# A change to a kernel

A Trainium2 kernel in raw Bass. Each change is traced through the code before it is run; then its result is given, and at the end why.

## The inputs

From the reference program:

~~~python
kernel_name = 'mk_perceiver_d2_seqx_r8_5d47d2'
~~~

The reference program's inputs, by name, type and shape:

~~~text
x: float32 [2, 128, 256]
ctx_2048: float32 [2, 2048, 256]
itok_BxS_0_1023: int32 [2, 128]
L0_xattn_W_kvc: float32 [256, 64]
L0_xattn_W_dq: float32 [256, 96]
L0_xattn_W_uq: float32 [96, 2048]
L0_xattn_W_qr: float32 [96, 1024]
L0_xattn_W_uk: float32 [64, 2048]
L0_xattn_W_kr: float32 [64, 64]
L0_xattn_W_uv: float32 [64, 2048]
L0_xattn_W_o: float32 [2048, 256]
L0_attn_W_in: float32 [1024, 256]
L0_attn_conv_w: float32 [512, 4]
L0_attn_conv_b: float32 [512]
L0_attn_W_x: float32 [160, 512]
L0_attn_W_dt: float32 [512, 128]
L0_attn_b_dt: float32 [512]
L0_attn_A_log: float32 [512, 16]
L0_attn_Dp: float32 [512]
L0_attn_W_out: float32 [256, 512]
L0_ffn_W1: float32 [1024, 256]
L0_ffn_W2: float32 [256, 1024]
L1_xattn_Wq: float32 [256, 256]
L1_xattn_bq: float32 [256]
L1_xattn_Wkv: float32 [256, 512]
L1_xattn_bkv: float32 [512]
L1_xattn_Wp: float32 [256, 256]
L1_xattn_bp: float32 [256]
L1_attn_weight_qkv: float32 [768, 256]
L1_attn_weight_out: float32 [256, 256]
L1_ffn_router_weight: float32 [8, 256]
L1_ffn_sh_gate: float32 [1024, 256]
L1_ffn_sh_up: float32 [1024, 256]
L1_ffn_sh_down: float32 [256, 1024]
L1_ffn_r_gate: float32 [128, 256]
L1_ffn_r_up: float32 [128, 256]
L1_ffn_r_down: float32 [256, 128]
~~~

## The kernel

This version passes the check below. Parts that the changes do not touch are left out, as marked.

~~~python
from contextlib import ExitStack
import concourse.bass as bass
from concourse import mybir
ALU = mybir.AluOpType
ACT = mybir.ActivationFunctionType
AX = mybir.AxisListType
F32 = mybir.dt.float32
BF16 = mybir.dt.bfloat16
F16 = mybir.dt.float16
U8 = mybir.dt.uint8
I32 = mybir.dt.int32
P = 128
B, L, D = 2, 128, 256
T = B * L
CH = D // P
NKEY = 2048
KEYS = B * NKEY
# ... lines 18 to 20 left out
H = 16
HD, KVC, QC, R = 128, 64, 96, 64
LOOKBACK = 8
WIN = LOOKBACK + 1
GQ = P // H
NG = T // GQ
GB = NG // B
GK = GQ * WIN
GK1 = GK + 1
MLA_SCALE = float((HD + R) ** -0.5)
DI, DS, DC, DR = 512, 16, 4, 128
ET = DI // P
S3 = 3 * 2 * DS
LP = L + DC - 1
FF = 1024
FT = FF // P
HW = D // H
PAIRS = H // 2
CK = 512
CT = CK // P
NC = KEYS // CK
# ... lines 42 to 44 left out
E = 8
CST = 316
W0A = H * QC + H * KVC + D + R
W0Q = CH * QC + CH * 2 * R + H * R
W0B = H * KVC + H * D
W1 = CH * 2 * DI + ET * (DR + S3) + DI + ET * D + ET * (DC + 3 + DS) + CH * 2 * D + D + CH
W2 = CH * FF + FT * D
W3 = 2 * (CH * D + D) + CH * 3 * D + CH * D + 2 * CH * (FF + P) + (FT + 1) * D + CH * E
ARENA = 40400
KT_AT = 25880
VT_AT = KT_AT + KEYS
# ... lines 56 to 62 stand in the diff
    return sum(on_vector(k // 4, k % 4) for k in range(n + 1))
class Chain:
    def __init__(self, engine, semaphore):
        self.engine, self.semaphore, self.n, self.off = engine, semaphore, 0, 0
    def __call__(self, ins):
        self.n += 1
        ins.then_inc(self.semaphore, 1)
        self.engine.wait_ge(self.semaphore, self.off + self.n)
def perceiver_kernel(nc, x_d, seg_d, segrep_d, ctx_d, ctxT_d, rope_d, cst_d, w0a_d, w0q_d, w0b_d, w1_d, w2_d, w3_d, fill_d, out_d):
    with ExitStack() as ctx:
# ... lines 73 to 80 left out
        ident, back = cst[:, 0:128], cst[:, 128:129]
        ones, negdiag, jidx = cst[:, 129:257], cst[:, 257:265], cst[:, 265:274]
        hmask = cst[:, 275:283]
        selector = cst[:, 283:315]
        identb = sb("identb", [P, P], BF16)
        selb = sb("selb", [P, 2 * DS], BF16)
        xres = sb("xres", [P, B, D])
        xn = sb("xn", [P, B, D])
        xnT = sb("xnT", [P, CH, T])
# ... lines 90 to 94 left out
        spare = sb("spare", [P, 1])
        w1 = sb("w1", [P, W1])
        vrow = sb("vrow", [P, PAIRS, KT * 2 * HW], F16)
        arena = sb("arena", [P, ARENA])
        at = [0]
# ... lines 100 to 164 left out
        kvg = take([NG, KVC])
        phase()
        krow = take([B, WIN, 2 * KVC])
        assert at[0] <= W0A
# ... lines 169 to 174 left out
        w_in = part(CH * 2 * DI).rearrange("p (c n) -> p c n", c=CH)
        w_x = part(ET * (DR + S3)).rearrange("p (c n) -> p c n", c=ET)
        w_dt = part(DI)
        w_out = part(ET * D).rearrange("p (c n) -> p c n", c=ET)
        conv_at = taken[0]
        conv_w = part(ET * DC).rearrange("p (t k) -> p t k", t=ET)
        conv_b, b_dt, dskip = part(ET), part(ET), part(ET)
        a_log = part(ET * DS).rearrange("p (t s) -> p t s", t=ET)
# ... lines 183 to 186 left out
        xpad = take([ET, B, LP])
        zT = take([ET * T])
        acc = take([ET, T])
        th = take([ET * T])
        xc = take([ET * T])
        dtT = take([T])
        bcT = take([T], rows=S3)
        delta = take([ET, T])
        u = take([ET, T])
        aneg = take([ET, DS])
        dA = take([2, ET, T])
        dbx = take([2, ET, T])
        hst = take([2, ET * T])
# ... lines 200 to 208 stand in the diff
        kmx = take([CT * H])
        krs = take([CT * H])
        ksc = take([NC * CT * H])
        tq = take([CT * H, HW])
# ... lines 213 to 216 left out
        assert at[0] <= KT_AT
        phase(KT_AT)
        kT = take([CH, KEYS], BF16)
        vT_at = at[0]
        assert vT_at == VT_AT
        vT = take([CH, KEYS])
        vmx = take([CH, NC + 1])
        vsc = sb("vsc", [P, CH])
        vrs = take([CH])
        ksT = take([NC // 2, P])
# ... lines 227 to 233 left out
        assert at[0] <= w2_at
        phase()
        s_sb = [take([KEYS]), arena[:, w2_at:w2_at + KEYS], w1[:, 0:KEYS]]
# ... lines 237 to 248 left out
        w3_at = cx_at
# ... lines 250 to 254 left out
        w3a = at[0] - w3_at
# ... lines 256 to 266 left out
        assert at[0] == vT_at + W3 - w3a
        w3b = arena[:, vT_at:at[0]]
# ... lines 269 to 291 left out
        tz = take([B])
        comb = take([B])
        tg = take([2, T])
        ga = take([2, T])
# ... lines 296 to 303 stand in the diff
        ld_x = sem("ld_x")
        ld_cst = sem("ld_cst")
        ld_segg = sem("ld_segg")
        ld_w0a = [sem(f"ld_w0a{k}") for k in range(2)]
# ... lines 308 to 312 left out
        kc_sb = sem("kc_sb")
        st_kv = sem("st_kv")
        ld_kvg = sem("ld_kvg")
        ld_w1 = sem("ld_w1")
# ... lines 317 to 319 left out
        dbx_ready = sem("dbx_ready")
        hc_made = sem("hc_made")
        ld_b = [sem(f"ld_b{k}") for k in range(4)]
        c_ps = sem("c_ps")
        acc_read = sem("acc_read")
# ... lines 325 to 328 left out
        conv_half = sem("conv_half")
        diag_made = sem("diag_made")
# ... lines 331 to 345 left out
        dt_sb = sem("dt_sb")
        st_bc = sem("st_bc")
        ld_w3a = sem("ld_w3a")
# ... lines 349 to 360 left out
        h_ready = sem("h_ready")
        hc_used = [sem(f"hc_used{k}") for k in range(2)]
        th_done = sem("th_done")
        delta_ready = sem("delta_ready")
# ... lines 365 to 393 left out
        v_sb = sem("v_sb")
        v_ps = sem("v_ps")
        xz = sem("xz")
        xz_sb = sem("xz_sb")
        conv = sem("conv")
        tanh_made = sem("tanh_made")
        z_gate = sem("z_gate")
        aneg_ready = sem("aneg_ready")
        dlin_abs = sem("dlin_abs")
# ... lines 403 to 423 left out
        dve_chain = sem("dve_chain")
# ... lines 425 to 433 left out
        xc_ready = sem("xc_ready")
# ... lines 435 to 445 left out
        ks_scr = dram("ks_scr", (H, KEYS), F32)
        kv_scr = dram("kv_scr", (T, WIN, KVC), F32)
        bc_scr = dram("bc_scr", (DS, 2, T), F32)
# ... lines 449 to 455 stand in the diff
            sp.dma_start(xres[:, :, :], x_d).then_inc(ld_x, 16)
            sp.dma_start(cst[:, :], cst_d).then_inc(ld_cst, 16)
            sp.dma_start(seg_i[:, :], seg_d).then_inc(ld_seg, 16)
            sp.dma_start(w0a[:, 0:HALF_A], w0a_d[:, 0:HALF_A]).then_inc(ld_w0a[0], 16)
            sp.dma_start(w0q[:, :], w0q_d).then_inc(ld_w0q, 16)
            sp.dma_start(w0a[:, HALF_A:W0A], w0a_d[:, HALF_A:W0A]).then_inc(ld_w0a[1], 16)
            sp.dma_start(segg_i[:, :], segrep_d).then_inc(ld_segg, 16)
            sp.wait_ge(got_rope[1], 16)
            columns_d = ctxT_d.rearrange("p (c k) -> p c k", c=CH)
            for b in range(B):
# ... lines 466 to 485 stand in the diff
            sp.wait_ge(ksT_sb, 1)
            for a in range(2 * CT):
                sp.dma_start(ks_scr.rearrange("h (j a p) -> a h j p", a=2 * CT, p=P)[a], ksT[a * H:(a + 1) * H, :, :])\
                  .then_inc(st_ks, 16)
            sp.wait_ge(st_ks, 16 * 2 * CT)
            def head_scales(h):
                sp.dma_start(ksb[h % 2], ks_scr[h:h + 1, :].partition_broadcast(P).rearrange("p o k -> p (o k)"))\
                  .then_inc(ld_ks[h % 2], 16)
            head_scales(0)
            sp.wait_ge(vq_ready, 4)
            sp.dma_start(w3b, w3_d[:, w3a:W3]).then_inc(ld_w3b, 16)
            sp.wait_ge(vr_tr, 8)
            head_scales(1)
            for h in range(2, H):
                sp.wait_ge(s_read, 8 * (h - 2) + 8)
                head_scales(h)
            for b in range(B):
                sp.wait_ge(y_ready, b + 1)
                sp.dma_start(out_d[:, b, :], xres[:, b, :]).then_inc(st_out, 16)
            sp.wait_ge(st_out, 16 * B)
        @block.gpsimd
        def _(pool):
            pool.memset(spare[:, :], 0.0).then_inc(half, 1)
# ... lines 509 to 520 left out
            for b in range(B):
                pool.indirect_dma_start(rrow[:, b, :], None, rope_d, bass.IndirectOffsetOnAxis(ap=idx[:, B + b:B + b + 1], axis=0))\
                    .then_inc(got_rope[b], 16)
# ... lines 524 to 538 stand in the diff
            pool.wait_ge(bk3_part, 1)
            pool.tensor_tensor(rest3[0:S3, :], b_k[0:S3, :], bk3[0:S3, :], ALU.subtract).then_inc(bk3_part, 1)
            pool.wait_ge(bk3_part, 2)
            pool.tensor_copy(bk3[2 * DS:4 * DS, :], rest3[2 * DS:4 * DS, :]).then_inc(bk3_ready, 1)
            pool.tensor_copy(bk3[4 * DS:S3, :], rest3[4 * DS:S3, :]).then_inc(bk3_part, 1)
            pool.wait_ge(bk3_part, 3)
            pool.tensor_tensor(rest3[4 * DS:S3, :], rest3[4 * DS:S3, :], bk3[4 * DS:S3, :], ALU.subtract).then_inc(bk3_part, 1)
# ... lines 546 to 555 stand in the diff
                    .then_inc(ksc_made, 1)
# ... lines 557 to 562 stand in the diff
            pool.wait_ge(c3_part, 1)
            pool.tensor_tensor(rest3[0:S3, :], bcT[0:S3, :], c3[0:S3, :], ALU.subtract).then_inc(c3_part, 1)
            pool.wait_ge(c3_part, 2)
            pool.tensor_copy(c3[2 * DS:4 * DS, :], rest3[2 * DS:4 * DS, :]).then_inc(c3_ready, 1)
            pool.tensor_copy(c3[4 * DS:S3, :], rest3[4 * DS:S3, :]).then_inc(c3_part, 1)
            pool.wait_ge(c3_part, 3)
            pool.tensor_tensor(rest3[4 * DS:S3, :], rest3[4 * DS:S3, :], c3[4 * DS:S3, :], ALU.subtract).then_inc(c3_part, 1)
            pool.wait_ge(c3_part, 4)
            pool.tensor_copy(c3[4 * DS:S3, :], rest3[4 * DS:S3, :]).then_inc(c3_ready, 1)
# ... lines 572 to 580 stand in the diff
                pool.wait_ge(hc_made, 2 * i + 2)
                pool.wait_ge(hc_used[1], i + 1)
                pool.tensor_tensor(th[:, :], th[:, :],
                                   hc[:, 1].rearrange("p t n -> p (t n)"), ALU.add).then_inc(hc_used[1], 1)
            pool.wait_ge(delta_ready, 2)
            pool.memset(th[:, :], 0.0).then_inc(hc_used[1], 1)
            pool.wait_ge(u_ready, 1)
            for i in range(NC - 1):
                input_of(i + 1, 0)
                if i + 2 < NC:
                    scales_of(i + 2)
                input_of(i + 1, 1)
                if i not in SUMS_PE:
# ... lines 594 to 599 left out
            def exponent(u):
# ... lines 601 to 605 left out
                pool.tensor_scalar(mx2[:, slot:slot + 1], mx1[:, slot:slot + 1], chunk[3], -1.0, ALU.max, ALU.mult).then_inc(mx_all, 1)
                pool.wait_ge(mx_all, 2 * u + 2)
                pool.tensor_scalar(nb[:, slot:slot + 1], mx2[:, slot:slot + 1], LN255, None, ALU.add).then_inc(nb_ready, 1)
            def query_columns(h):
                pool.tensor_scalar(qz[h // 8][:, h % 8, :], qT2[:, h // 8, :], hmask[:, h % 8:h % 8 + 1], None, ALU.mult)\
# ... lines 611 to 616 left out
            for unit in range(UNITS):
                exponent(unit)
                if unit == 2:
                    pool.wait_ge(ld_w3a, 16)
                    for c in range(CH):
                        pool.tensor_scalar(w_p[:, c, :], w_p[:, c, :], vsc[:, c:c + 1], None, ALU.mult).then_inc(wp_scaled, 1)
                    for b in range(B):
                        pool.tensor_tensor(xres[:, b, :], xres[:, b, :], b_p[:, :], ALU.add).then_inc(wp_scaled, 1)
# ... lines 625 to 631 left out
        def _(act):
# ... lines 633 to 639 left out
            act.activation(identb[:, :], ident, ACT.Copy).then_inc(identb_ready, 1)
            act.activation(selb[:, :], selector, ACT.Copy).then_inc(identb_ready, 1)
# ... lines 642 to 644 left out
            act.activation(w_qall[0:QC, :, KVC:2 * KVC], w_qr[0:QC, :, :], ACT.Copy).then_inc(wq_made, 1)
# ... lines 646 to 648 left out
            act.wait_ge(pe_step, QLAT)
            act.activation(q_cT[0:QC, :], bank(7, 0, T, 0, QC), ACT.Copy).then_inc(qlat_sb, 1)
# ... lines 651 to 653 left out
            act.wait_ge(pe_step, WABS)
# ... lines 655 to 666 left out
            def key_rows(b):
                for n in range(3 * b, 3 * b + 3):
                    act.wait_ge(kpr, n + 1)
                    act.activation(krow[:, b, 3 * (n % 3):3 * (n % 3) + 3, 0:KVC],
                                   bank(6 + n % 2, 0, 3 * P).rearrange("p (j k) -> p j k", j=3)[:, :, 0:KVC], ACT.Copy)\
                       .then_inc(kc_sb, 1)
            def key_cat(b):
                for n in range(3 * b, 3 * b + 3):
                    act.wait_ge(kt_tr, n + 1)
                    act.activation(kcat[:, b, 3 * (n % 3):3 * (n % 3) + 3, :],
                                   bank(2 + n % 2, 0, 3 * P).rearrange("p (j k) -> p j k", j=3), ACT.Copy).then_inc(kt_sb, 1)
# ... lines 678 to 688 left out
            def mean(b, c):
                act.wait_ge(ld_cT, 16 * B * CH)
                keys = vT[:, c, b * NKEY:(b + 1) * NKEY]
                act.activation(keys, keys, ACT.Copy, accum_out=mT[:, CH * b + c:CH * b + c + 1]).then_inc(means, 1)
            key_cat(0)
            key_rows(1)
# ... lines 695 to 702 left out
            def prob_columns(n):
                act.wait_ge(pt_tr, n + 1)
                act.activation(pT[0:GK1, 4 * n:4 * n + 4, :], bank(2 + n % 2, 0, 512, 0, GK1)
                               .rearrange("p (g r) -> p g r", g=4), ACT.Copy).then_inc(pt_sb, 1)
            def latent_columns(n):
                act.wait_ge(pv0, n + 1)
                act.activation(oT.rearrange("k p (g i) -> k g p i", i=GQ)[:, 8 * n:8 * n + 8],
                               bank(4 + n % 2, 0, 512).rearrange("k (g p i) -> k g p i", g=8, p=PAIRS), ACT.Copy).then_inc(ot_sb, 1)
            for n in range(2):
                prob_columns(n)
            act.wait_ge(pe_step, MLAT)
            for b in range(B):
                act.activation(kvg[0:1, b * GB:(b + 1) * GB, :], bank(7, b * KVC, KVC, 0, 1).unsqueeze(1)
                               .broadcast_to([1, GB, KVC]), ACT.Copy, scale=1.0 / NKEY).then_inc(kvm_ready, 1)
            for n in range(2, 4):
                prob_columns(n)
# ... lines 719 to 733 stand in the diff
            def integers(i):
                act.wait_ge(k_scaled, i + 1)
                link(act.activation(tq_f, tq_f, ACT.Identity, bias=cst[:, 274:275]))
                if i:
                    act.wait_ge(kt_ps, i)
                act.activation(kint.rearrange("p t d -> p (t d)"), tq_f, ACT.Identity, bias=cst[:, 315:316]).then_inc(kint_ready, 1)
            def key_columns(i):
                act.wait_ge(kt_ps, i + 1)
                act.activation(kT[:, :, i * CK:(i + 1) * CK], bank(4, 0, 512).bitcast(BF16).rearrange("r (c k) -> r c k", c=CH),
                               ACT.Copy).then_inc(kT_sb, 1)
            integers(0)
# ... lines 745 to 775 stand in the diff
                if i:
                    act.wait_ge(h_ready, 2 * i + s - 1)
                for t in range(ET):
                    ins = act.activation(dA[:, s, t, :].rearrange("p (b l) -> p b l", b=B)[:, :, 1:L],
                                         delta[:, t, :].rearrange("p (b l) -> p b l", b=B)[:, :, 1:L], ACT.Exp,
# ... lines 781 to 803 stand in the diff
                v = vT[:, n // 2, (n % 2) * KEYS // 2:(n % 2 + 1) * KEYS // 2]
                act.activation(v, v, ACT.Identity, bias=cst[:, 274:275], scale=vrs[:, n // 2:n // 2 + 1]).then_inc(v_round, 1)
            act.wait_ge(vsc_ready, 1)
# ... lines 807 to 812 left out
            for n in range(4):
                act.wait_ge(ff_q, n + 1)
                act.activation(aT[:, 2 * n:2 * n + 2, :], hq[:, 2 * n:2 * n + 2, :], ACT.Gelu_apprx_tanh, scale=0.1)\
                   .then_inc(ff_a, 1)
            columns(3, 0)
            act.activation(spare[:, :], spare[:, :], ACT.Exp)
            def value_rows(n):
                m, q = n // 4, n % 4
                act.wait_ge(vr_tr, n + 1)
                act.activation(vrow.rearrange("k p (t n) -> k t p n", n=2 * HW)[:, 8 * q:8 * q + 8, 4 * m:4 * m + 4, :],
                               bank(6 - n % 2, 0, 512).bitcast(BF16).rearrange("k (t p n) -> k t p n", t=8, p=4), ACT.Copy)\
                   .then_inc(vr_sb, 1)
            def query_columns(b):
                act.wait_ge(pe_step, (Q_TR0, Q_TR1)[b])
                act.activation(qT2[:, :, b * L:(b + 1) * L], bank((4, 7)[b], 0, L).bitcast(BF16).rearrange("r (c q) -> r c q", c=CH),
                               ACT.Copy).then_inc(qT_sb, 1)
# ... lines 829 to 836 left out
            def probabilities(u):
# ... lines 838 to 841 left out
                if u < LAST:
                    act.activation(out8[:, :, 0], s_sb[u % 3], ACT.Exp,
                                   bias=nb[:, u % 3:u % 3 + 1], accum_out=zall[:, u:u + 1]).then_inc(p_ready, 1)
                    return
                for k, z in enumerate((zall[:, u:u + 1], zlast[:, 0:1], zlast[:, 1:2])):
                    keys = (slice(0, NKEY), slice(NKEY, NKEY * 3 // 2), slice(NKEY * 3 // 2, KEYS))[k]
                    act.activation(out8[:, keys, 0], s_sb[u % 3][:, keys], ACT.Exp,
                                   bias=nb[:, u % 3:u % 3 + 1], accum_out=z).then_inc(p_ready, 1)
            def columns16(u, c):
# ... lines 851 to 854 left out
                act.activation(ptr[:, c, :].bitcast(F32), bank(4 + n % 3, 0, 512), ACT.Copy).then_inc(ptr_sb[1], 1)
# ... lines 856 to 863 left out
            for b in range(B):
                act.wait_ge(pe_step, (ON_TR0, ON_TR1)[b])
# ... lines 866 to 869 left out
            act.wait_ge(pe_step, VALUE0_MADE)
            act.activation(orow[:, 0, :], bank(5, 0, D), ACT.Copy).then_inc(oa_first, 1)
            act.wait_ge(pe_step, Q_MADE)
            act.activation(q1[:, :], bank(2, 0, D), ACT.Copy, scale=HW ** -0.5).then_inc(q1_sb, 1)
            def self_columns(b):
                act.wait_ge(pe_step, (OA_TR0, OA_TR1)[b])
# ... lines 876 to 878 left out
            act.activation(e2[:, :, :], s2[:, :, :], ACT.Exp).then_inc(e2_ready, 1)
# ... lines 880 to 884 left out
            act.activation(te[:, :, :], te[:, :, :], ACT.Exp).then_inc(te_ready, 1)
# ... lines 886 to 891 left out
        def _(dve):
            link = Chain(dve, dve_chain)
            def normalise(k, arrive=None, apart=False):
# ... lines 895 to 898 left out
                for b in range(B):
# ... lines 900 to 907 left out
                    dve.tensor_scalar(ln_ve[:, b:b + 1], ln_mv[:, b, 1:2], EPS, None, ALU.add).then_inc(ln_var, 1)
# ... lines 909 to 917 left out
            for b in range(B):
                ins = dve.tensor_scalar(idx[:, b:b + 1], base[:, b:b + 1], float(b * NKEY), None, ALU.add)
            ins.then_inc(idx_ready, 1)
# ... lines 921 to 942 left out
            for n in range(6):
# ... lines 944 to 946 left out
                dve.wait_ge(kc_sb, n + 1)
# ... lines 948 to 954 left out
                ins = dve.tensor_tensor(r[:, 1, :, R // 2:R], raw[:, :, 0:R // 2], angles[:, :, R + R // 2:2 * R], ALU.mult)
                ins.then_inc(kr_ps, 1)
                dve.wait_ge(kr_ps, n + 1)
                dve.tensor_tensor(krow[:, b, 3 * f:3 * f + 3, KVC:2 * KVC], r[:, 0], r[:, 1], ALU.add).then_inc(kr_sb, 1)
            def largest_scores(b):
# ... lines 960 to 962 left out
                dve.tensor_tensor(s, s, m.unsqueeze(2).broadcast_to([P, GB, GK1]), ALU.subtract).then_inc(sc_ready, 1)
            def probabilities_of(b):
                s, m = sc[:, b * GB:(b + 1) * GB, :], mx[:, b * GB:(b + 1) * GB]
                dve.wait_ge(sc_exp, b + 1)
                link(dve.tensor_reduce(m, s, AX.X, ALU.add))
                link(dve.reciprocal(m, m))
                dve.tensor_tensor(s, s, m.unsqueeze(2).broadcast_to([P, GB, GK1]), ALU.mult).then_inc(probs, 1)
            for n in range(8):
                dve.wait_ge(scored, n + 1)
                dve.tensor_tensor(sc[:, 4 * n:4 * n + 4, 1:GK1], bank(n % 2, 0, 4 * GK).rearrange("p (g k) -> p g k", g=4),
                                  mask[:, 4 * n:4 * n + 4, 1:GK1], ALU.add).then_inc(sc_ps, 1)
# ... lines 974 to 986 left out
            def scaled_keys(i):
                dve.wait_ge(ksc_made, i + 1)
                link(dve.reciprocal(krs[:, :], ksc[:, i * CT * H:(i + 1) * CT * H]))
                if i:
# ... lines 991 to 1004 stand in the diff
                ins = dve.tensor_tensor(xres[:, b, :], bank(b, 0, D), xres[:, b, :], ALU.add)
                if b == B - 1:
                    ins.then_inc(mla_done, 1)
                    dve.wait_ge(mla_done, 1)
# ... lines 1009 to 1029 stand in the diff
                ins = dve.tensor_scalar(acc[:, t, :], bank(5 + t // 2, (t % 2) * T, T), b_dt[:, t:t + 1], None, ALU.add)
            ins.then_inc(acc_read, 1)
            dve.wait_ge(pe_step, DBC)
            dve.tensor_copy(bcT[0:S3, :], bank(4, T, T, 0, S3)).then_inc(dt_sb, 1)
# ... lines 1034 to 1049 stand in the diff
                    dve.wait_ge(hc_made, 2 * i - 1 + s)
                dve.wait_ge(dA_ready, 2 * i + s + 1)
                dve.wait_ge(dbx_ready, 2 * i + s + 1)
                dve.tensor_tensor_scan(hst[:, s, :], dA[:, s].rearrange("p t n -> p (t n)"),
                                       dbx[:, s].rearrange("p t n -> p (t n)"), 0.0, ALU.mult, ALU.add).then_inc(h_ready, 1)
            def read_out(i, s):
                dve.wait_ge(h_ready, 2 * i + s + 1)
                if i:
                    dve.wait_ge(hc_used[s], i + s)
# ... lines 1059 to 1066 stand in the diff
                    key_maxima(i + 2)
# ... lines 1068 to 1086 stand in the diff
                                               in1=zT[:, n * 512:(n + 1) * 512], op0=ALU.mult, op1=ALU.mult).then_inc(gated, 1)
            def integer_values(n):
                half = slice((n % 2) * KEYS // 2, (n % 2 + 1) * KEYS // 2)
                dve.wait_ge(v_round, n + 1)
                dve.tensor_scalar(vqb[:, n // 2, half], vT[:, n // 2, half], MAGIC, QMAX, ALU.subtract, ALU.min).then_inc(vq_ready, 1)
            integer_values(0)
            def mixed(b):
                dve.wait_ge(added_out, MIX_OUT + b + 1)
                dve.tensor_tensor(xres[:, b, :], bank(2 + b, 0, D), xres[:, b, :], ALU.add).then_inc(res_added, 1)
# ... lines 1096 to 1099 left out
            for n in range(4):
                h2 = hq[:, 2 * n:2 * n + 2, :].rearrange("p m t -> p (m t)")
                dve.wait_ge(ff_h, n + 1)
                link(dve.tensor_scalar(h2, bank(n, 0, 512), 10.0, 32767.0, ALU.mult, ALU.min))
                link(dve.tensor_scalar(h2, h2, -32768.0, MAGIC, ALU.max, ALU.add))
# ... lines 1105 to 1110 left out
            def fed(b):
                dve.wait_ge(added_out, FF_OUT + b + 1)
                dve.tensor_tensor(xres[:, b, :], bank(4 + b, 0, D), xres[:, b, :], ALU.add).then_inc(res_added, 1)
                dve.wait_ge(res_added, B + b + 1)
            normalise(3, fed, apart=True)
            def integer_queries(b):
                dve.wait_ge(pe_step, (Q_PS0, Q_PS1)[b])
# ... lines 1118 to 1130 left out
            def maxima(u, c):
# ... lines 1132 to 1138 left out
                keys = slice(c * 1024, (c + 1) * 1024)
# ... lines 1140 to 1142 left out
            def columns16(u, c):
# ... lines 1144 to 1147 left out
                dve.tensor_scalar(ptr[:, c, :], bank(4 + n % 3, 0, 512).bitcast(F16), -1024.0, None, ALU.add).then_inc(ptr_sb[0], 1)
# ... lines 1149 to 1167 left out
            for b in range(B):
                ins = dve.tensor_tensor(onrm[:, b, :].rearrange("q (h d) -> q h d", d=HW),
                                        bank(7, 0, 512).rearrange("q (h b d) -> q b h d", h=H, b=B)[:, b],
                                        rz.rearrange("q (h b) -> q b h", b=B)[:, b].unsqueeze(2).broadcast_to([P, H, HW]), ALU.mult).then_inc(on_rows, 1)
# ... lines 1172 to 1190 left out
            for m in range(2):
                ins = dve.tensor_tensor(pv2[:, m, :].rearrange("p (h d) -> p h d", d=HW),
# ... lines 1193 to 1202 left out
            for b in range(B):
                ins = dve.max(top[:, b, :], bank(7, b * E, E))
# ... lines 1205 to 1218 left out
            for b in range(B):
                ins = dve.scalar_tensor_tensor(out=xres[:, b, :], in0=bank(6, b * D, D), scalar=comb[:, b:b + 1], in1=xres[:, b, :],
# ... lines 1221 to 1226 left out
        def _(pe):
# ... lines 1228 to 1365 left out
            mm.then_inc(pe_step, 1)
            prob_columns(2)
            prob_columns(3)
            def keys(i):
                if i > 1:
                    pe.wait_ge(k_scaled, i)
                k_at = 2 if i else 6
                for a in range(2):
                    pe.matmul(bank(k_at + a, 0, 2 * D), selb[0:S3, 0:1].broadcast_to([S3, P]),
                              bk3[0:S3, :].unsqueeze(1).broadcast_to([S3, 2, D]),
                              start=True, stop=False, skip_group_check=True)
                    for t in range(2):
                        for c in range(CH):
                            k = (2 * a + t) * P
                            mm = pe.matmul(bank(k_at + a, t * D, D), vT[:, c, i * CK + k:i * CK + k + P], w_kv[:, c, 0:D],
                                           start=False, stop=(c == CH - 1), skip_group_check=True)
                mm.then_inc(k_ps, 1)
            def values_of(i, m):
                if i:
                    pe.wait_ge(v_sb, 2 * i + m - 1)
                for c in range(CH):
                    mm = pe.matmul(bank(m, 0, CK), w_kv[:, c, D + m * P:D + (m + 1) * P], vT[:, c, i * CK:(i + 1) * CK],
                                   start=(c == 0), stop=(c == CH - 1))
                mm.then_inc(v_ps, 1)
# ... lines 1390 to 1398 left out
            pe.wait_ge(ld_kvg, 16 * WIN)
# ... lines 1400 to 1405 left out
            pe.wait_ge(ld_w1, 16)
            keys(0)
# ... lines 1408 to 1411 left out
            attended(1)
            pe.wait_ge(k_scaled, 1)
            columns(1, 0)
            keys(1)
# ... lines 1416 to 1460 stand in the diff
                for s in range(2):
                    n = DS + 2 * i + s
                    mm = pe.matmul(bank(5, s * T, T), selb[0:S3, n:n + 1].broadcast_to([S3, P]), c3[0:S3, :],
                                   start=True, stop=True)
                mm.then_inc(c_ps, 1)
            def sum_of(i, s, rows):
                pe.wait_ge(hc_made, 2 * i + s + 1)
                for n in range(2):
                    mm = pe.matmul(bank(6 + n, 0, 512), ident, rows[:, n * 512:(n + 1) * 512],
                                   start=False, stop=True, skip_group_check=True)
# ... lines 1471 to 1495 stand in the diff
            mm.then_inc(ks_ps, 1)
            pe.wait_ge(hc_used[1], NC)
            sum_of(NC - 2, 1, th)
            first_sum(NC - 1)
            pe.wait_ge(hc_made, 2 * NC)
            for n in range(2):
                pe.matmul(bank(6 + n, 0, 512), ident, hc[:, 1].rearrange("p t n -> p (t n)")[:, n * 512:(n + 1) * 512],
                          start=False, stop=True, skip_group_check=True).then_inc(th_done, 1)
            pe.wait_ge(k_scaled, NC)
            for b in range(B):
                for t in range(ET):
                    if b == 0:
                        pe.wait_ge(gated, t // 2 + 1)
                    mm = pe.matmul(bank(2 + b, 0, D), acc[:, t, b * L:(b + 1) * L], w_out[:, t, :],
                                   start=(t == 0), stop=(t == ET - 1))
# ... lines 1511 to 1517 left out
            pe.wait_ge(v_sb, 2 * NC)
            pe.wait_ge(res_added, B)
            for m in range(FT):
                for c in range(CH):
                    mm = pe.matmul(bank(m // 2, (m % 2) * T, T), w_f1[:, c, m * P:(m + 1) * P], xnT[:, c, :],
# ... lines 1523 to 1533 left out
            pe.wait_ge(ld_w3a, 16)
            for b in range(B):
                pe.matmul(bank(2 + b, 0, D), ones[0:1, 0:P], b_q[0:1, :], start=True, stop=False, skip_group_check=True)
            def queries(b):
# ... lines 1538 to 1541 left out
                mm.then_inc(pe_step, 1)
# ... lines 1543 to 1554 left out
            def query_columns(b):
# ... lines 1556 to 1559 left out
                mm.then_inc(pe_step, 1)
# ... lines 1561 to 1803 left out
~~~

## The check

Each version is built for the chip and then run in the instruction-level simulator with its race detector on. The run must end, and the outputs must be finite and agree with the reference within bounds. A version can fail by a data race, a semaphore race, a deadlock, NaN or inf, wrong values, a read of memory that it has not written, or a refusal by the build. The simulator fills memory that was never written with NaN and refuses most reads of bytes that still belong to an earlier tile.

## Change 1, to the kernel above

~~~diff
--- before.py
+++ after.py
@@ -56,7 +56,7 @@
 HALF_A = H // 2 * (QC + KVC)
 UNITS = B * H
 LAST = UNITS - 1
-SUMS_PE = (2, 4, 6)
+SUMS_PE = (0, 2, 4, 6)
 def on_vector(u, c):
     return c == 0 or u == LAST - 1 or (u == LAST and c < 3)
 def on_vector_until(n):
@@ -200,9 +200,7 @@
         hc = take([2, ET, T])
         bcb = take([4, T])
         w2_at = at[0]
-        zth = arena[:, 0:ET * T]
-        taps_at = w2_at + W2
-        diag = arena[:, taps_at:taps_at + ET * DC * P].rearrange("p (t k n) -> p t k n", t=ET, k=DC)
+        diag = dbx[:, 1, 0:2, :].rearrange("p t (k n) -> p (t k) n", k=2)
         w2 = take([W2])
         cx_at = at[0]
         at[0] += 2 * CT * D
@@ -296,8 +294,8 @@
         hT = take([FT + 1, T])
         assert at[0] <= 2 * KEYS
         pe_step = sem("pe_step")
-        (QLAT, WABS, MLAT, DLAT, DLIN, DBC, Q_PS0, Q_PS1, Q_TR0, Q_TR1, ON_TR0, ON_TR1, VALUE0_MADE, Q_MADE,
-         KEYS_MADE, VALUES_MADE, OA_TR0, OA_TR1, LOGITS) = range(1, 20)
+        (QLAT, WABS, MLAT, LAST_TAPS, DLAT, DLIN0, DLIN1, DBC, B_ROWS, Q_PS0, Q_PS1, Q_TR0, Q_TR1, ON_TR0, ON_TR1, VALUE0_MADE, Q_MADE,
+         KEYS_MADE, VALUES_MADE, OA_TR0, OA_TR1, LOGITS) = range(1, 23)
         added_out = sem("added_out")
         MIX_OUT, FF_OUT, X_OUT, SA_OUT = range(0, 4 * B, B)
         ld_seg = sem("ld_seg")
@@ -449,7 +447,7 @@
         def bank(k, at_, n, row=0, rows=P):
             return ps[row:row + rows, k, at_:at_ + n]
         def turned_bank(k, b):
-            return 7 if b == 0 else {1: 0, 3: 1}.get(k, 6)
+            return 7 if b == 0 else 1 if k == 3 else 6
         block = ctx.enter_context(nc.Block())
         @block.sync
         def _(sp):
@@ -466,20 +464,29 @@
                 for c in range(CH):
                     sp.dma_start(vT[:, c, b * NKEY:(b + 1) * NKEY], columns_d[:, c, b * NKEY:(b + 1) * NKEY]).then_inc(ld_cT, 16)
             sp.dma_start(w0b[:, :], w0b_d).then_inc(ld_w0b, 16)
+            def key_rows(b):
+                sp.wait_ge(kc_sb, 3 * b + 3)
+                sp.dma_start(kv_scr[b * L:(b + 1) * L, :, :], krow[:, b, :, 0:KVC]).then_inc(st_kv, 16)
+            key_rows(0)
+            key_rows(1)
+            sp.wait_ge(st_kv, 32)
+            for j in range(WIN):
+                sp.dma_start(kvg[1 + j * GQ:1 + (j + 1) * GQ, :, :], kv_scr[:, j, :].rearrange("(g i) k -> i g k", i=GQ))\
+                  .then_inc(ld_kvg, 16)
             sp.dma_start(w1[:, :], w1_d).then_inc(ld_w1, 16)
             sp.wait_ge(mla_done, 1)
             def inputs(n):
-                if n >= 4:
+                if n >= 6:
                     sp.wait_ge(dbx_ready, n - 3)
                 sp.dma_start(bcb[:, n % 4, :], bc_scr[n:n + 1, 0, :].partition_broadcast(P).rearrange("p o t -> p (o t)"))\
                   .then_inc(ld_b[n % 4], 16)
             sp.dma_start(w2[:, :], w2_d).then_inc(ld_w2, 16)
+            sp.dma_start(arena[:, w3_at:w3_at + w3a], w3_d[:, 0:w3a]).then_inc(ld_w3a, 16)
             sp.wait_ge(dt_sb, 2)
             sp.dma_start(bc_scr.rearrange("s a t -> a s t"), bcT[0:2 * DS, :]).then_inc(st_bc, 16)
             sp.wait_ge(st_bc, 16)
-            for n in range(DS):
+            for n in range(2, DS):
                 inputs(n)
-            sp.dma_start(arena[:, w3_at:w3_at + w3a], w3_d[:, 0:w3a]).then_inc(ld_w3a, 16)
             sp.wait_ge(th_done, 2)
             sp.dma_start(p8.rearrange("p a n -> p (a n)").bitcast(F32), fill_d.partition_broadcast(P).rearrange("p o n -> p (o n)"))\
               .then_inc(ld_p8, 16)
@@ -524,15 +531,6 @@
             for b in range(B):
                 pool.wait_ge(got_rows[b], 16)
                 pool.wait_ge(got_rope[b], 16)
-            def key_rows(b):
-                pool.wait_ge(kc_sb, 3 * b + 3)
-                pool.dma_start(kv_scr[b * L:(b + 1) * L, :, :], krow[:, b, :, 0:KVC]).then_inc(st_kv, 16)
-            key_rows(0)
-            key_rows(1)
-            pool.wait_ge(st_kv, 32)
-            for j in range(WIN):
-                pool.dma_start(kvg[1 + j * GQ:1 + (j + 1) * GQ, :, :], kv_scr[:, j, :].rearrange("(g i) k -> i g k", i=GQ))\
-                    .then_inc(ld_kvg, 16)
             pool.wait_ge(ld_w1, 16)
             pool.wait_ge(scored, 8)
             pool.tensor_copy(bk3[0:S3, :], b_k[0:S3, :]).then_inc(bk3_part, 1)
@@ -546,10 +544,6 @@
             pool.wait_ge(bk3_part, 4)
             pool.tensor_copy(bk3[4 * DS:S3, :], rest3[4 * DS:S3, :]).then_inc(bk3_ready, 1)
             pool.wait_ge(bk3_ready, 2)
-            pool.wait_ge(conv_half, 1)
-            for t in range(ET):
-                for n in range(DC):
-                    pool.tensor_scalar(diag[:, t, n, :], ident, conv_w[:, t, n:n + 1], None, ALU.mult).then_inc(diag_made, 1)
             def scales_of(i):
                 pool.wait_ge(kmx_made, i + 1)
                 pool.tensor_scalar(ksc[:, i * CT * H:(i + 1) * CT * H], kmx[:, :], 1.0 / QMAX, 1e-8, ALU.mult, ALU.max)\
@@ -557,6 +551,9 @@
             root(1, 0)
             scales_of(0)
             root(1, 1)
+            pool.wait_ge(conv_half, 1)
+            for n in range(DC):
+                pool.tensor_scalar(diag[:, n, :], ident, conv_w[:, ET - 1, n:n + 1], None, ALU.mult).then_inc(diag_made, 1)
             scales_of(1)
             pool.wait_ge(dt_sb, 2)
             pool.tensor_copy(c3[0:S3, :], bcT[0:S3, :]).then_inc(c3_part, 1)
@@ -572,9 +569,8 @@
             pool.wait_ge(c3_ready, 2)
             def input_of(i, s):
                 n = 2 * i + s
-                pool.wait_ge(ld_b[n % 4], 16 * (n // 4) + 16)
-                if i:
-                    pool.wait_ge(h_ready, 2 * i)
+                pool.wait_ge(ld_b[n % 4], 16 * ((n + 2) // 4))
+                pool.wait_ge(h_ready, 2 * i)
                 pool.tensor_tensor(dbx[:, s], u[:, :, :], bcb[:, n % 4, :].unsqueeze(1).broadcast_to([P, ET, T]), ALU.mult)\
                     .then_inc(dbx_ready, 1)
             def sum_of(i):
@@ -719,15 +715,12 @@
             exponentials(1)
             latent_columns(0)
             latent_columns(1)
-            act.wait_ge(ld_w1, 16)
-            link(act.activation(aneg[:, :, :], a_log, ACT.Exp))
-            act.activation(aneg[:, :, :], aneg[:, :, :], ACT.Copy, scale=-1.0).then_inc(aneg_ready, 1)
             for n in range(4, 8):
                 prob_columns(n)
             latent_columns(2)
             latent_columns(3)
             def values_of(i, m):
-                act.wait_ge(v_ps, 2 * i + 2)
+                act.wait_ge(v_ps, 2 * i + m + 1)
                 act.activation(vT[:, m, i * CK:(i + 1) * CK], bank(m, 0, CK), ACT.Identity, bias=b_v[:, m:m + 1])\
                    .then_inc(v_sb, 1)
             tq_f = tq.rearrange("p a b -> p (a b)")
@@ -745,31 +738,46 @@
             columns(1, 0)
             columns(1, 1)
             key_columns(0)
+            act.wait_ge(ld_w1, 16)
             act.wait_ge(conv_half, 1)
-            for m in range(2):
+            def inner(m):
                 act.wait_ge(xz, m + 1)
                 act.activation(xpad[:, 2 * m:2 * m + 2, :, DC - 1:LP], bank(m, 0, 512)
                                .rearrange("p (t b l) -> p t b l", t=2, b=B), ACT.Copy).then_inc(xz_sb, 1)
+                for t in range(2 * m, min(2 * m + 2, ET - 1)):
+                    ins = act.activation(acc[:, t, :], bank(m, (t % 2) * T, T), ACT.Identity, bias=conv_b[:, t:t + 1],
+                                         scale=conv_w[:, t, DC - 1:DC])
+                ins.then_inc(xz_sb, 1)
+            def gate(m):
+                act.wait_ge(xz, 3 + m)
+                act.activation(zT[:, m * 512:(m + 1) * 512], bank((6, 0)[m], 0, 512), ACT.Copy).then_inc(xz_sb, 1)
+            inner(0)
+            inner(1)
+            link(act.activation(aneg[:, :, :], a_log, ACT.Exp))
+            act.activation(aneg[:, :, :], aneg[:, :, :], ACT.Copy, scale=-1.0).then_inc(aneg_ready, 1)
+            gate(0)
             acc_f = acc.rearrange("p t n -> p (t n)")
+            act.wait_ge(conv, 1)
+            act.activation(th[:, 0:512], acc_f[:, 0:512], ACT.Tanh).then_inc(tanh_made, 1)
+            act.wait_ge(pe_step, LAST_TAPS)
+            link(act.activation(acc[:, ET - 1, :], bank(5, 0, T), ACT.Identity, bias=conv_b[:, ET - 1:ET]))
+            act.wait_ge(conv, 2)
+            act.activation(th[:, 512:1024], acc_f[:, 512:1024], ACT.Tanh).then_inc(tanh_made, 1)
+            gate(1)
+            act.wait_ge(xz_sb, 6)
+            act.activation(hst[:, 0, :], zT[:, :], ACT.Tanh, scale=0.5).then_inc(tanh_made, 1)
+            act.preload_act_table_set("natural_log_exp_and_others")
             for m in range(2):
-                act.wait_ge(conv, m + 1)
+                act.wait_ge(pe_step, (DLIN0, DLIN1)[m])
+                if m == 0:
+                    act.wait_ge(xc_ready, 2)
                 for t in range(2 * m, 2 * m + 2):
-                    ins = act.activation(acc[:, t, :], bank(5 + m, (t % 2) * T, T), ACT.Identity, bias=conv_b[:, t:t + 1])
-                link(ins)
-                act.activation(th[:, m * 512:(m + 1) * 512], acc_f[:, m * 512:(m + 1) * 512], ACT.Tanh).then_inc(tanh_made, 1)
-            integers(1)
-            act.wait_ge(pe_step, DLAT)
-            act.activation(dtT[:, :], bank(7, 0, T), ACT.Copy).then_inc(dt_sb, 1)
-            act.wait_ge(pe_step, DLIN)
-            for t in range(ET):
-                ins = act.activation(th[:, t * T:(t + 1) * T], bank(5 + t // 2, (t % 2) * T, T), ACT.Abs, bias=b_dt[:, t:t + 1])
-                if t % 2:
-                    ins.then_inc(dlin_abs, 1)
-            act.wait_ge(dlin_abs, 2)
-            link(act.activation(th[:, :], th[:, :], ACT.Exp, scale=-1.0))
+                    ins = act.activation(th[:, t * T:(t + 1) * T], bank(5 + m, (t % 2) * T, T), ACT.Abs, bias=b_dt[:, t:t + 1])
+                ins.then_inc(dlin_abs, 1)
+                act.wait_ge(dlin_abs, m + 1)
+                link(act.activation(th[:, m * 512:(m + 1) * 512], th[:, m * 512:(m + 1) * 512], ACT.Exp, scale=-1.0))
             for m in range(2):
                 act.activation(th[:, m * 512:(m + 1) * 512], th[:, m * 512:(m + 1) * 512], ACT.Ln, bias=1.0).then_inc(sp_ln, 1)
-            act.activation(spare[:, :], spare[:, :], ACT.Exp)
             act.wait_ge(aneg_ready, 1)
             act.wait_ge(delta_ready, 2)
             def decay(i, s):
@@ -781,23 +789,18 @@
                                          scale=aneg[:, t, 2 * i + s:2 * i + s + 1])
                 ins.then_inc(dA_ready, 1)
             decay(0, 0)
+            for m in range(CH):
+                values_of(0, m)
             decay(0, 1)
-            for i in range(2):
-                for m in range(CH):
-                    values_of(i, m)
+            integers(1)
             for i in range(NC - 1):
                 decay(i + 1, 0)
                 key_columns(i + 1)
                 decay(i + 1, 1)
+                for m in range(CH):
+                    values_of(i + 1, m)
                 if i + 2 < NC:
-                    for m in range(CH):
-                        values_of(i + 2, m)
                     integers(i + 2)
-            for m in range(2):
-                act.wait_ge(xz, 3 + m)
-                act.activation(zT[:, m * 512:(m + 1) * 512], bank(m, 0, 512), ACT.Copy).then_inc(xz_sb, 1)
-            act.wait_ge(xz_sb, 4)
-            act.activation(zth[:, :], zT[:, :], ACT.Tanh, scale=0.5).then_inc(tanh_made, 1)
             act.wait_ge(ks_ps, 1)
             act.activation(ksT.rearrange("r j k -> r (j k)"), bank(4, 0, 512), ACT.Copy).then_inc(ksT_sb, 1)
             def rounded(n):
@@ -991,14 +994,11 @@
                     dve.wait_ge(kint_ready, i)
                 dve.tensor_tensor(tq[:, :, :], raw_keys(i), krs.unsqueeze(2).broadcast_to([P, CT * H, HW]), ALU.mult).then_inc(k_scaled, 1)
             def attended(b):
-                if not b:
+                if b == 0:
                     dve.wait_ge(ld_w1, 16)
                     taps = w1[:, conv_at:conv_at + ET * DC + ET]
                     dve.tensor_scalar(taps, taps, 0.5, None, ALU.mult).then_inc(conv_half, 1)
-                    dve.wait_ge(st_kv, 32)
-                    dve.memset(xpad[:, :, :, 0:DC - 1], 0.0)
                 else:
-                    link(dve.memset(dA[:, :, :, :], 0.0))
                     key_maxima(0)
                     scaled_keys(0)
                 dve.wait_ge(mla_out, b + 1)
@@ -1009,21 +1009,39 @@
                 else:
                     link(ins)
             normalise(1, attended, apart=True)
+            link(dve.memset(xpad[:, :, :, 0:DC - 1], 0.0))
+            dve.memset(dA.rearrange("p s t (b l) -> p (s t b) l", b=B)[:, :, 0:1], 0.0)
             key_maxima(1)
             scaled_keys(1)
             def largest(i):
                 dve.wait_ge(v_sb, 2 * i + 2)
                 dve.tensor_reduce(vmx[:, :, i:i + 1], vT[:, :, i * CK:(i + 1) * CK], AX.X, ALU.max,
                                   apply_absolute_value=True).then_inc(vmx_made, 1)
+            for m in range(2):
+                dve.wait_ge(xz_sb, 2 * m + 2)
+                for n in range(DC - 1):
+                    for t in range(2 * m, min(2 * m + 2, ET - 1)):
+                        a = acc[:, t, :].rearrange("p (b l) -> p b l", b=B)
+                        ins = dve.scalar_tensor_tensor(out=a, in0=xpad[:, t, :, n:n + L], scalar=conv_w[:, t, n:n + 1], in1=a,
+                                                       op0=ALU.mult, op1=ALU.add)
+                    if n < DC - 2:
+                        link(ins)
+                ins.then_inc(conv, 1)
             acc_f = acc.rearrange("p t n -> p (t n)")
             for m in range(2):
+                half_of = slice(m * 512, (m + 1) * 512)
                 dve.wait_ge(tanh_made, m + 1)
-                dve.scalar_tensor_tensor(out=xc[:, m * 512:(m + 1) * 512], in0=th[:, m * 512:(m + 1) * 512], scalar=1.0,
-                                         in1=acc_f[:, m * 512:(m + 1) * 512], op0=ALU.add, op1=ALU.mult).then_inc(xc_ready, 1)
+                dve.scalar_tensor_tensor(out=xc[:, half_of], in0=th[:, half_of], scalar=1.0, in1=acc_f[:, half_of],
+                                         op0=ALU.add, op1=ALU.mult).then_inc(xc_ready, 1)
             dve.wait_ge(xc_ready, 2)
             for t in range(ET):
                 ins = dve.tensor_scalar(hc[:, 0, t, :], xc[:, t * T:(t + 1) * T], dskip[:, t:t + 1], None, ALU.mult)
             ins.then_inc(skip, 1)
+            dve.wait_ge(pe_step, DLAT)
+            dve.tensor_copy(dtT[:, :], bank(7, 0, T)).then_inc(dt_sb, 1)
+            dve.wait_ge(tanh_made, 3)
+            dve.scalar_tensor_tensor(out=zT[:, :], in0=hst[:, 0, :], scalar=1.0, in1=zT[:, :], op0=ALU.add, op1=ALU.mult)\
+               .then_inc(z_gate, 1)
             for t in range(ET):
                 if t % 2 == 0:
                     dve.wait_ge(dlin_abs, t // 2 + 1)
@@ -1034,16 +1052,18 @@
             dve.wait_ge(acc_read, 1)
             delta_f, u_f = delta.rearrange("p t n -> p (t n)"), u.rearrange("p t n -> p (t n)")
             for m in range(2):
+                half_of = slice(m * 512, (m + 1) * 512)
                 dve.wait_ge(sp_ln, m + 1)
-                dve.scalar_tensor_tensor(out=delta_f[:, m * 512:(m + 1) * 512], in0=acc_f[:, m * 512:(m + 1) * 512], scalar=0.0,
-                                         in1=th[:, m * 512:(m + 1) * 512], op0=ALU.max, op1=ALU.add).then_inc(delta_ready, 1)
+                dve.scalar_tensor_tensor(out=delta_f[:, half_of], in0=acc_f[:, half_of], scalar=0.0, in1=th[:, half_of],
+                                         op0=ALU.max, op1=ALU.add).then_inc(delta_ready, 1)
             dve.wait_ge(delta_ready, 2)
             dve.tensor_tensor(u_f, delta_f, xc[:, :], ALU.mult).then_inc(u_ready, 1)
             dve.wait_ge(skip_read, 1)
+            dve.wait_ge(z_gate, 1)
             dve.wait_ge(u_ready, 1)
-            for s in range(2):
-                dve.wait_ge(ld_b[s], 16)
-                dve.tensor_tensor(dbx[:, s], u[:, :, :], bcb[:, s, :].unsqueeze(1).broadcast_to([P, ET, T]), ALU.mult)\
+            dve.wait_ge(pe_step, B_ROWS)
+            def first_input(s):
+                dve.tensor_tensor(dbx[:, s], u[:, :, :], bank(4, s * T, T).unsqueeze(1).broadcast_to([P, ET, T]), ALU.mult)\
                    .then_inc(dbx_ready, 1)
             def scan(i, s):
                 if i:
@@ -1059,8 +1079,12 @@
                 dve.wait_ge(c_ps, i + 1)
                 dve.tensor_tensor(hc[:, s], hst[:, s, :].rearrange("p (t n) -> p t n", t=ET),
                                   bank(5, s * T, T).unsqueeze(1).broadcast_to([P, ET, T]), ALU.mult).then_inc(hc_made, 1)
+            first_input(0)
+            scan(0, 0)
+            first_input(1)
             for i in range(NC):
-                scan(i, 0)
+                if i:
+                    scan(i, 0)
                 scan(i, 1)
                 read_out(i, 0)
                 if i + 2 < NC:
@@ -1068,19 +1092,11 @@
                 read_out(i, 1)
                 if i + 2 < NC:
                     scaled_keys(i + 2)
-                if i + 2 < NC:
-                    largest(i + 1)
-                if i == NC - 2:
-                    largest(0)
-                    largest(NC - 1)
-                    dve.wait_ge(tanh_made, 3)
-                    dve.scalar_tensor_tensor(out=zT[:, :], in0=zth[:, :], scalar=1.0, in1=zT[:, :], op0=ALU.add, op1=ALU.mult)\
-                       .then_inc(z_gate, 1)
+                largest(i)
             dve.wait_ge(vmx_made, NC)
             link(dve.tensor_reduce(vmx[:, :, NC:NC + 1], vmx[:, :, 0:NC], AX.X, ALU.max))
             link(dve.tensor_scalar(vsc[:, :], vmx[:, :, NC], 1.0 / QMAX, 1e-8, ALU.mult, ALU.max))
             dve.reciprocal(vrs[:, :], vsc[:, :]).then_inc(vsc_ready, 1)
-            dve.wait_ge(z_gate, 1)
             for n in range(2):
                 dve.wait_ge(th_done, n + 1)
                 dve.scalar_tensor_tensor(out=acc_f[:, n * 512:(n + 1) * 512], in0=bank(6 + n, 0, 512), scalar=0.5,
@@ -1416,45 +1432,50 @@
             columns(1, 1)
             key_columns(0)
             pe.wait_ge(ln_cols, 2 * B)
-            def into_inner(m):
+            def into_inner(m, at):
                 for t in range(2):
                     for c in range(CH):
-                        mm = pe.matmul(bank(m % 2, t * T, T), w_in[:, c, (2 * m + t) * P:(2 * m + t + 1) * P], xnT[:, c, :],
+                        mm = pe.matmul(bank(at, t * T, T), w_in[:, c, (2 * m + t) * P:(2 * m + t + 1) * P], xnT[:, c, :],
                                        start=(c == 0), stop=(c == CH - 1))
                 mm.then_inc(xz, 1)
-            into_inner(0)
-            into_inner(1)
-            pe.wait_ge(diag_made, ET * DC)
-            for m in range(2):
-                pe.wait_ge(xz_sb, m + 1)
-                for t in range(2 * m, 2 * m + 2):
-                    for n in range(DC):
-                        mm = pe.matmul(bank(5 + m, (t % 2) * T, T), diag[:, t, n, :], xpad[:, t, :, n:n + L],
-                                       start=(n == 0), stop=(n == DC - 1))
-                mm.then_inc(conv, 1)
-            values_of(0, 0)
+            into_inner(0, 0)
+            into_inner(1, 1)
+            into_inner(2, 6)
+            pe.wait_ge(diag_made, DC)
+            pe.wait_ge(xz_sb, 3)
+            for n in range(DC):
+                mm = pe.matmul(bank(5, 0, T), diag[:, n, :], xpad[:, ET - 1, :, n:n + L], start=(n == 0), stop=(n == DC - 1))
+            mm.then_inc(pe_step, 1)
+            into_inner(3, 0)
             for c in range(ET):
                 pe.wait_ge(xc_ready, c // 2 + 1)
                 mm = pe.matmul(bank(7, 0, T), w_x[:, c, 0:DR], xc[:, c * T:(c + 1) * T], start=(c == 0), stop=(c == ET - 1))
             mm.then_inc(pe_step, 1)
             pe.wait_ge(dt_sb, 1)
+            pe.wait_ge(xz_sb, 5)
             for t in range(ET):
                 mm = pe.matmul(bank(5 + t // 2, (t % 2) * T, T), w_dt[:, t * P:(t + 1) * P], dtT[:, :], start=True, stop=True)
-            mm.then_inc(pe_step, 1)
+                if t % 2:
+                    mm.then_inc(pe_step, 1)
             pe.wait_ge(kT_sb, 1)
             for c in range(ET):
                 mm = pe.matmul(bank(4, T, T, 0, S3), w_x[:, c, DR:DR + S3], xc[:, c * T:(c + 1) * T],
                                start=(c == 0), stop=(c == ET - 1))
             mm.then_inc(pe_step, 1)
+            pe.wait_ge(xz_sb, 6)
+            values_of(0, 0)
+            pe.wait_ge(dt_sb, 2)
+            for s in range(2):
+                mm = pe.matmul(bank(4, s * T, T), selector[0:2 * DS, s:s + 1].broadcast_to([2 * DS, P]), bcT[0:2 * DS, :],
+                               start=True, stop=True)
+            mm.then_inc(pe_step, 1)
             values_of(0, 1)
             pe.wait_ge(skip, 1)
-            pe.wait_ge(dlin_abs, 2)
             pe.wait_ge(acc_read, 1)
             for n in range(2):
                 mm = pe.matmul(bank(6 + n, 0, 512), ident, hc[:, 0].rearrange("p t n -> p (t n)")[:, n * 512:(n + 1) * 512],
                                start=True, stop=True)
             mm.then_inc(skip_read, 1)
-            pe.wait_ge(dt_sb, 2)
             def read_rows(i):
                 if i:
                     pe.wait_ge(hc_made, 2 * i)
@@ -1471,25 +1492,21 @@
                 return mm
             def first_sum(i):
                 sum_of(i, 0, hc[:, 0].rearrange("p t n -> p (t n)")).then_inc(hc_used[0], 1)
-            pe.wait_ge(acc_read, 1)
+            keys(2)
             pe.wait_ge(c3_ready, 2)
             read_rows(0)
-            values_of(1, 0)
-            values_of(1, 1)
             for i in range(NC - 1):
+                if i == 0:
+                    pe.wait_ge(dbx_ready, 2)
                 key_columns(i + 1)
-                if i == NC - 2:
-                    pe.wait_ge(v_sb, CH * NC)
-                    into_inner(2)
-                    into_inner(3)
-                if i + 2 < NC:
-                    keys(i + 2)
-                    values_of(i + 2, 0)
-                    values_of(i + 2, 1)
+                values_of(i + 1, 0)
+                values_of(i + 1, 1)
                 first_sum(i)
                 if i in SUMS_PE:
                     sum_of(i, 1, hc[:, 1].rearrange("p t n -> p (t n)")).then_inc(hc_used[1], 1)
                 read_rows(i + 1)
+                if i + 3 < NC:
+                    keys(i + 3)
             pe.wait_ge(kT_sb, NC)
             for j in range(NC // 2):
                 mm = pe.transpose(bank(4, j * P, P), ksc[:, j * P:(j + 1) * P], ident)
~~~

### Trace

1. The hunks, in order.
- `SUMS_PE` gains 0.
- `zth` goes. `diag` moves from `taps_at` (the cx area) into `dbx[:, 1, 0:2, :]` and now holds 4 matrices.
- `pe_step` gains LAST_TAPS, DLIN0, DLIN1 and B_ROWS. `turned_bank(1, 1)` becomes 6.
- SP takes the `kv_scr` and `kvg` DMAs, loads w3a earlier, and starts `inputs` at n = 2.
- Pool loses those DMAs, writes 4 diag matrices after `root(1, 1)`, and gets a new `ld_b` count.
- ACT gains `inner` and `gate`, moves `aneg`, splits the Exp, and reorders the `values_of` calls.
- DVE moves the xpad memset after `normalise(1, ...)`, clears only column 0 of dA, and runs three taps of tiles 0 to 2. It also evacuates dtT, makes the z gate early and makes the first two inputs from bank 4.
- PE convolves only tile 3, in bank 5. `into_inner` uses banks 0, 1, 6, 0, and B rows go to bank 4.

2. SUMS_PE. PE now adds `hc[:, 1]` for i = 0, 2, 4, 6, and Pool skips those. The increments of `hc_used[1]` are one from Pool's `memset(th)` plus one for each of i = 0..6, which makes 8. `pe.wait_ge(hc_used[1], NC)` wants 8. For i = 1 the Pool sum waits for `hc_used[1]` at 2, which needs both the memset and PE's sum 0. The counts agree.

3. The shape and place of diag. `dbx` is [P, 2, 4, 256]. The slice [2, 256] with k = 2 gives (t k) = 4 matrices of 128 columns, so `diag[:, n, :]` is 128 by 128. The place is offset 10840 of the arena, with xpad at 0. Could an attention tile still be live there? Pool writes after `root(1, 1)`, which belongs to normalise 1 of b = 1, and that follows `dve.wait_ge(mla_done, 1)`. The body of `root` is left out, but its input is that variance. The later overwrite of dbx[:, 1] by `first_input(1)` waits for B_ROWS, issued on PE after LAST_TAPS, and PE's matmuls complete in program order. No clash there.

4. The kv DMAs on SP. `key_rows(b)` waits for `kc_sb` 3 and 6, and the two stores bring `st_kv` to 32. The nine gathers bring `ld_kvg` to 16 * WIN, which PE waits for. The dropped `dve.wait_ge(st_kv, 32)` guarded xpad against krow. PE's `ld_kvg` wait comes before `mla_out`, and DVE waits for that before its new memset, so that guard is replaced transitively. SP waits here only on ACT work that precedes w1 and on its own two stores, so no cycle appears.

5. w3a early. Its destination starts at cx_at = 16984 + 4096 = 21080. Old `diag` lay there; it has moved. `ksc`, at 23256, was already live when the old load ran, so a load reaching it would have clashed before. The exact length is in left-out lines. The load follows `mla_done`, as w2 does.

6. `inputs` and `ld_b`. Slots 0 and 1 are first loaded by n = 4 and 5, with 16 * ((4 + 2) // 4) = 16. Slots 2 and 3 are loaded by n = 2 and 3, also 16. n = 6 wants 32. The last, n = 15, gives 16 * 4 = 64 on slot 3, which has loads 3, 7, 11, 15. For reuse, n = 6 waits for `dbx_ready` 3, meaning inputs 0, 1, 2 are done, so slot 2 is free. Exact.

7. xpad, the moved memset. The old line stood in `attended(0)`, ahead of later DVE increments that everything downstream waited for. Now it is `link(dve.memset(xpad[:, :, :, 0:DC - 1], 0.0))`, after the whole of `normalise(1, ...)`. Who reads columns 0 to 2? DVE's taps do, on the same engine after the link. PE does too: `xpad[:, ET - 1, :, n:n + L]` for n = 0, 1, 2 covers columns 0 to 2 of tile 3.

What does PE wait for before that read? There is `diag_made` at 4, `xz_sb` at 3 and, earlier, `ln_cols` at 2B and `k_scaled` at 1.
- `diag_made`: Pool runs `scales_of(0)` (`kmx_made` 1, from `attended(1)`), `root(1, 1)` and `conv_half`. All these DVE signals precede the memset. `scales_of(1)`, whose `kmx_made` 2 comes after the memset, is placed after the diag writes.
- `xz_sb` 3: ACT waits for `conv_half`, `ld_w1` and `xz`, and `xz` comes from PE after `ln_cols`.
- `ln_cols`: ACT copies of transposes of rows that normalise 1 produced, so again work before the memset.
- `k_scaled` 1: `scaled_keys(0)` in `attended(1)`, before the memset.

The link's semaphore `dve_chain` is waited for by DVE itself. The first later DVE signals are `kmx_made` 2, `k_scaled` 2 and `conv`. PE reaches `k_scaled` 2 only in `keys(2)`, and `conv` only through `xc_ready`, both after the taps. `key_columns(0)` is left out, but it concerns `kint_ready`, which `integers(0)` makes from `k_scaled` 1.

No printed wait leads from the memset to PE's read. The engines have their own instruction streams and synchronise only through semaphores, as the Trainium skill's "Trainium Architecture — The Big Picture" states. The memset would normally land first in time, but nothing orders it: a write on DVE and a read on PE of the same bytes.

8. dA. The memset covers column 0 of 16 (s, t, b) rows, while `decay` writes columns 1 onward, disjointly. The scan is on DVE after several later linked instructions, so the memset is complete by then.

9. Convolution counts. `inner(m)` increments `xz_sb` twice, giving 1 to 4, and DVE waits for 2 and 4. `gate(0)` makes 5 and `gate(1)` makes 6. Tile 3 gets all four taps through bank 5, and tiles 0 to 2 get tap 3 from ACT and the rest from DVE. The halving covers `conv_w` and `conv_b`. The arithmetic matches.

10. Banks. Bank 0 is rewritten by `into_inner(3, 0)` after `xz_sb` 3, past all reads in `inner(0)`. Bank 6 is rewritten for dlin after `xz_sb` 5. Bank 5 is rewritten after `dt_sb` 1, which follows `tanh_made` 2 and hence ACT's read. Bank 4 is taken for B rows after `dt_sb` 2, and `key_columns(1)` waits for `dbx_ready` 2. `values_of(0, 0)` waits for `xz_sb` 6. All guarded.

11. hst as scratch. ACT writes `hst[:, 0, :]`, DVE reads it for the z gate, and `z_gate` is waited for before the first scan overwrites it. No cycle: `gate(1)` needs `into_inner(3, 0)`, which PE issues before it waits for `xc_ready`.

12. Weighing. Counts, banks and values hold up. The one fault is step 7: PE's three pad-reading taps of tile 3 are unordered against the DVE memset of xpad. The values would probably still be right, so a race report is what would be met first. The remaining doubt is an ordering wait inside a left-out helper. The forecast is a data race.

Verdict before the run: it fails with a data race (chance of passing: 20 in 100).

### Result

The version failed with a data race.

~~~text
RaceCondition: Single-core race (core 0)
READ(arena) without proper synchronization with prior op WRITE(arena) which is DVE instruction #91, but this READ is only synchronized with DVE instructions through #90.
Prior Instruction I-1482 : DVE Memset out=[dt.float32@arena_set:[[40400, 128], [131, 8], [1, 3]]] mode=Const constant=0  update:S[dve_chain]++1
Current Instruction I-2857 :  PE Matmult wait:S[xz_sb]>=3 out=[dt.float32@ps_set+2560:[[4096, 128], [1, 256]]] in=[dt.float32@arena_set+786:[[40400, 128], [131, 2], [1, 128]], dt.float32@arena_set+10840:[[40400, 128], [1, 128]]] start_tensor_calc=True stop_tensor_calc=False tile_size=(128, 128) tile_position=(0, 0) 
~~~

## Trying a fix

Step 7 found this fault. DVE instruction #91, I-1482, is `link(dve.memset(xpad[:, :, :, 0:DC - 1], 0.0))`; I-2857 is the first tile-3 tap at arena offset 786, ordered only through #90. The repair must give PE a count raised after that memset. The dA memset behind the link can carry it.

~~~diff
--- before.py
+++ after.py
@@ -395,4 +395,5 @@
         xz_sb = sem("xz_sb")
         conv = sem("conv")
+        pad_cleared = sem("pad_cleared")
         tanh_made = sem("tanh_made")
         z_gate = sem("z_gate")
@@ -1011,5 +1012,5 @@
             normalise(1, attended, apart=True)
             link(dve.memset(xpad[:, :, :, 0:DC - 1], 0.0))
-            dve.memset(dA.rearrange("p s t (b l) -> p (s t b) l", b=B)[:, :, 0:1], 0.0)
+            dve.memset(dA.rearrange("p s t (b l) -> p (s t b) l", b=B)[:, :, 0:1], 0.0).then_inc(pad_cleared, 1)
             key_maxima(1)
             scaled_keys(1)
@@ -1443,4 +1444,5 @@
             into_inner(2, 6)
             pe.wait_ge(diag_made, DC)
+            pe.wait_ge(pad_cleared, 1)
             pe.wait_ge(xz_sb, 3)
             for n in range(DC):
~~~

The link makes DVE wait for the xpad memset before it issues the dA memset, so `pad_cleared` at 1 covers both writes, and PE waits for it before all four taps. It has one increment and one wait. DVE reaches it after `normalise(1, ...)`, whose rows PE has already used for `into_inner`, so no cycle appears. One more semaphore is taken. A second race hidden behind this one, in the scratch tiles or left-out helpers, is the main doubt. Chance of passing: 82 in 100.

The patched version failed with a data race.

~~~text
RaceCondition: Single-core race (core 0)
WRITE(arena) without proper synchronization with prior op READ(arena) which is PE instruction #385, but this WRITE is only synchronized with PE instructions through #382.
Prior Instruction I-2891 :  PE Matmult out=[dt.float32@ps_set+512:[[4096, 128], [1, 512]]] in=[dt.float32@arena_set+29976:[[40400, 128], [1, 512]], dt.float32@w1_set+4956:[[5854, 128], [1, 128]]] start_tensor_calc=True stop_tensor_calc=False tile_size=(128, 128) tile_position=(0, 0) 
Current Instruction I-694 : ACT Activation wait:S[v_ps]>=1 out=[dt.float32@arena_set+29976:[[40400, 128], [1, 512]]] in=[dt.float32@ps_set:[[4096, 128], [1, 512]], dt.float32@w1_set+5852:[[5854, 128], [1, 1]], 1, 0] func=ActivationFunctionType.Identity  update:S[v_sb]++1
~~~

### A second try, on top of the first

The race on the xpad memset is gone; another fault that it hid now shows. ACT's I-694, `values_of(0, 0)`, overwrites the 512 columns at arena offset 29976, `vT[:, 0, 0:CK]`. PE's I-2891 is the first matmul of `values_of(0, 1)`, into bank 1, and it reads those columns, since both m read both c chunks of `vT`. ACT waits for `v_ps` at 1, which covers PE through #382; the read is #385. The line that set it off is `act.wait_ge(v_ps, 2 * i + m + 1)`: m = 0 waits only for the first product, yet writes in place over an input of the second. A repair must put both m of chunk i before either write, so the count must be 2 * i + 2 again. The same line serves all eight chunks. The new order of calls stays.

~~~diff
--- before.py
+++ after.py
@@ -722,5 +722,5 @@
             latent_columns(3)
             def values_of(i, m):
-                act.wait_ge(v_ps, 2 * i + m + 1)
+                act.wait_ge(v_ps, 2 * i + 2)
                 act.activation(vT[:, m, i * CK:(i + 1) * CK], bank(m, 0, CK), ACT.Identity, bias=b_v[:, m:m + 1])\
                    .then_inc(v_sb, 1)
~~~

At 2 * i + 2 PE has completed all four matmuls of chunk i, so neither write meets a pending read. The risk is a cycle. PE's `values_of(i, 1)` waits only for `v_sb` at 2 * i, from the previous chunk. For i = 0 it needs `dt_sb` at 2, which precedes `delta_ready` and hence ACT's first decay. The later `key_columns` need integers that ACT makes before the next values. No cycle appears; a third hidden race remains the doubt. Chance of passing: 80 in 100.

The patched version passed the check.

The last run confirms the two repairs together; the first alone failed, the second was not run alone, and the patched version was not run on a chip. Both cure their races. `pad_cleared` also waits for the dA memset, which PE does not need; an increment on the xpad memset would do. The old `v_ps` count gives up ACT's m = 0 write beside `values_of(i, 1)`. The "already used" of the first try is false: no printed wait puts `into_inner` before the increment; those rows merely precede it.

## Why change 1 failed

In the kernel before change 1 the memset stood in `attended(0)`, ahead of `scaled_keys(0)`, so `pe.wait_ge(k_scaled, 1)` covered it. `values_of` waited for `2 * i + 2`, both products of the chunk.

The rule comes from the Trainium skill's "Trainium Architecture — The Big Picture": engines synchronise only through semaphores, and unsynced access is a real hazard. A chip thus has no guarantee either. Whether PE would ever get there first is not run. An in-place write likewise has to wait for the last read of its bytes.

The trace in hindsight. Step 7 decided the first run, naming the pair, the bytes and the exhausted waits that the message confirms.

Step 12 is false in "The one fault is step 7", and in "Counts, banks and values hold up" as to the count on `v_ps`: change 1 also lowered the count in `values_of` on ACT, and the run of the first try reported that race once the memset was ordered. No step opened that line. The patched version puts the count back to `2 * i + 2`.

Step 3 (the body of `root`), step 5 (the w3a length) and step 4 (where `mla_out` is incremented) rested on left-out lines. The patched version keeps their lines, so the check found no fault in them.

To carry over. When an initialising memset moves later on its engine, find for each other engine that reads those bytes a wait, direct or through further engines, on an increment made by the memset, by a later compute instruction or drain of its engine, or behind a wait that covers the memset; a semaphore that only its own engine waits for does not by itself order another engine. When a wait count before an in-place write is lowered, list every read of the old bytes, on any engine, that the new count no longer covers.
